# A change to a kernel

A Trainium2 kernel in raw Bass. Each change is traced through the code before it is run; then its result is given, and at the end why.

## The inputs

The reference program's inputs, by name, type and shape:

~~~text
L0_attn_x: float32 [16, 512, 128]
L0_attn_Wq: float32 [128, 128]
L0_attn_bq: float32 [128]
L0_attn_Wk: float32 [128, 128]
L0_attn_bk: float32 [128]
L0_attn_Wv: float32 [128, 128]
L0_attn_bv: float32 [128]
L0_attn_Wo: float32 [128, 128]
L0_attn_norm_w: float32 [8]
L0_ffn_in_proj_w: float32 [384, 128]
L0_ffn_in_proj_b: float32 [384]
L0_ffn_out_proj_w: float32 [128, 128]
L0_ffn_out_proj_b: float32 [128]
L0_ffn_ln1_g: float32 [128]
L0_ffn_ln1_b: float32 [128]
L0_ffn_ln2_g: float32 [128]
L0_ffn_ln2_b: float32 [128]
L0_ffn_wg: float32 [128, 8]
L0_ffn_w1: float32 [8, 128, 512]
L0_ffn_b1: float32 [8, 512]
L0_ffn_w2: float32 [8, 512, 128]
L0_ffn_b2: float32 [8, 128]
~~~

## The kernel

This version passes the check below. Parts that the changes do not touch are left out, as marked.

~~~python
from contextlib import ExitStack
import numpy as np
import concourse.bass as bass
from concourse import mybir
ALU = mybir.AluOpType
ACT = mybir.ActivationFunctionType
F32 = mybir.dt.float32
BF16 = mybir.dt.bfloat16
AX = mybir.AxisListType.X
P = 128
D = 128
LB, NS = 16, 512
# ... lines 13 to 20 left out
E, FF = 8, 512
# ... lines 22 to 30 left out
    def prev(self):
        return Batch(self.i, self.off - 1)
# ... lines 33 to 38 left out
class Signal:
    def __init__(self, sem, per):
        self.sem, self.per = sem, per
    def by(self, b, n=None):
        const = b.off * self.per + (self.per if n is None else n) + 1
# ... lines 44 to 121 left out
        squared = squared_attention_and_experts(nc, t, bank, everything)
        program(nc, lasting.enter_context(nc.Block()), prep, soft, squared)
def program(nc, block, prep, soft, squared):
    Turn, TURNS, AHEAD, LAST = squared.Turn, squared.TURNS, squared.AHEAD, squared.LAST
    two = range(2)
    b0 = Batch(0, 0)
# ... lines 128 to 130 left out
    def T(name):
        return Turn(b0, AHEAD, name)
# ... lines 133 to 162 left out
    def _(pe):
# ... lines 164 to 178 left out
        squared.pe_xT(b0, T("xT'"))
        soft.pe_step(s14)
        soft.v_s_banks_free(pe)
        for c in range(TT):
            squared.pe_qkv(b0, c, T(f"qkv'{c}"))
# ... lines 184 to 188 left out
        squared.pe_y1T(b0, T("y1T'"))
        squared.pe_logits(b0, T("lg'"))
        squared.pe_rank(b0, T("rank'"))
        soft.banks_free(pe)
        squared.scores_zeroed(pe)
        squared.pe_body(b0, TURNS)
        with pe.Fori(0, LASTB) as i:
            for o in (1, 2):
                squared.pe_body(Batch(i, o), TURNS)
        squared.pe_body(Batch(LASTB, 1), LAST)
    @block.scalar
    def _(act):
# ... lines 201 to 212 left out
        squared.act_xT(b0, T("xT'"))
# ... lines 214 to 222 left out
        squared.act_y1T(b0, T("y1T'"))
        squared.act_gate(b0)
        soft.memory_free(act)
        squared.act_body(b0, TURNS)
        with act.Fori(0, LASTB) as i:
            for o in (1, 2):
                squared.act_body(Batch(i, o), TURNS)
        squared.act_body(Batch(LASTB, 1), LAST)
    @block.gpsimd
    def _(pool):
# ... lines 233 to 244 left out
                soft.pool_step(Batch(i, o))
        s13, s14, s15, s16 = after_loop
        squared.pool_rstd(b0)
        soft.pool_step(s13)
        soft.pool_step(s14)
        soft.pool_step(s15)
        squared.pool_newton(b0)
        prep.tables_in(pool)
        squared.pool_cos(b0)
        soft.pool_step(s16)
        soft.memory_free(pool)
        squared.pool_body(b0, zero, before=False)
        with pool.Fori(0, LASTB) as i:
            for o in (1, 2):
                squared.pool_body(Batch(i, o), zero)
        last_b = Batch(LASTB, 1)
        squared.pool_body(last_b, zero, more=False)
        squared.pool_rstd2(last_b)
        squared.pool_gain(last_b)
    @block.vector
    def _(dve):
        prep.dve_zero()
        soft.zeros_in(dve)
        prep.first_in(dve)
        soft.dve_step(Batch(0, -3))
        prep.dve_column()
        soft.dve_step(Batch(0, -2))
        soft.dve_step(Batch(0, -1))
        prep.rest_in(dve)
        prep.dve_tables()
        prep.dve_experts()
        soft.dve_step(b0)
        with dve.Fori(0, IN_LOOP) as i:
            for o in (1, 2):
                soft.dve_step(Batch(i, o))
        s13, s14, s15, s16 = after_loop
        squared.dve_stats(b0)
        soft.dve_step(s13)
        squared.dve_xn(b0)
        soft.dve_step(s14)
        for c in range(TT):
            squared.dve_qkv(b0, c, T(f"qkv'{c}"))
        soft.dve_step(s15)
        squared.dve_ms(b0)
        prep.tables_in(dve)
        squared.dve_qn(b0)
        squared.dve_swap(b0)
        soft.dve_step(s16)
        squared.dve_rope(b0)
        squared.dve_qm(b0)
        squared.dve_zero_scores()
        squared.dve_gate(b0, T("lg'"))
        squared.dve_gate_sum(b0)
# ... lines 298 to 303 stand in the diff
                squared.dve_body(Batch(i, o), TURNS)
        last_b = Batch(LASTB, 1)
        squared.dve_body(last_b, LAST)
        squared.dve_ln2(last_b, Turn(last_b, LAST, "bias"))
        squared.dve_residual(last_b, Turn(last_b, LAST, "out"))
        squared.dve_norm2(last_b)
        squared.dve_out(last_b)
def preparation(nc, t, bank, m):
    opT, mexp, cpad, rope, nw, b2m, trig, b1T = (m[k] for k in ("opT", "mexp", "cpad", "rope", "nw", "b2m", "trig", "b1T"))
    pe, act, pool, dve = nc.tensor, nc.scalar, nc.gpsimd, nc.vector
    FC = FF // P
    sb, sem = m["sb"], m["sem"]
    w1T = sb("w1T", [P, E, FC, D])
    w2 = sb("w2", [P, E, FC, D])
    b1pad = sb("b1pad", [P, E, FC, TT * E])
    c32 = sb("c32", [TT * E, D])
    B_PB, B_C, B_M = bank[5], bank[5], bank[6:8]
    first_loaded, rest_loaded, experts_loaded = sem("first_loaded"), sem("rest_loaded"), sem("experts_loaded")
    b1pad_zeroed, rope_ready, b1pad_ready, pb_full, pb_ready = (
        sem(n) for n in ("b1pad_zeroed", "rope_ready", "b1pad_ready", "pb_full", "pb_ready"))
    m_full, m_read, c_full, c_ready, cpad_ready = (
        sem(n) for n in ("m_full", "m_read", "c_full", "c_ready", "cpad_ready"))
    early, *rest = m["loads"]
    rest += [(m["upper"][:], t["c_upper"]), (b2m[:], t["b2m"])]
    def act_loads():
        act.dma_start(*early).then_inc(first_loaded, 16)
        for to, src in rest:
            act.dma_start(to, src).then_inc(rest_loaded, 16)
        for e in range(0, E, 2):
            act.dma_start(w1T[:, e:e + 2], t["w1T"][:, e:e + 2]).then_inc(experts_loaded, 16)
            act.dma_start(w2[:, e:e + 2], t["w2"][:, e:e + 2]).then_inc(experts_loaded, 16)
    def first_in(eng):
        eng.wait_ge(first_loaded, 16)
    def rest_in(eng):
        eng.wait_ge(rest_loaded, 16 * len(rest))
    def pool_fill():
        nc.gpsimd.memset(m["mhalf"][:], -0.5)
        nc.gpsimd.memset(m["lneps"][:], LN_EPS)
        nc.gpsimd.memset(m["ones"][:], 1.0)
        nc.gpsimd.memset(m["eps"][:], RMS_EPS)
        nc.gpsimd.memset(m["carry"][:], 0.0)
    def pe_column():
        nc.tensor.matmul(B_PB[:, 0:1], opT[:], m["bcol"][:, 2:3], start=True, stop=True).then_inc(pb_full, 1)
    def dve_column():
        dve.wait_ge(pb_full, 1)
        nc.vector.tensor_tensor(m["pbcol"][:], B_PB[:, 0:1], m["bcol"][:, 3:4], ALU.add).then_inc(pb_ready, 1)
        dve.wait_ge(pb_ready, 1)
    def pe_experts():
        for e in range(E):
            if e % 2 == 0:
                pe.wait_ge(experts_loaded, 16 * E)
            if e >= 2:
# ... lines 356 to 392 left out
    phase = Phase()
    phase.act_loads = act_loads
    phase.first_in = first_in
    phase.rest_in = rest_in
    phase.pool_fill = pool_fill
    phase.pe_column = pe_column
    phase.dve_column = dve_column
    phase.pe_experts = pe_experts
    phase.dve_zero = dve_zero
    phase.dve_tables = dve_tables
    phase.dve_experts = dve_experts
    phase.tables_in = tables_in
    return phase
def softmax_attention(nc, t, bank, m):
# ... lines 407 to 421 left out
    xT = [sb(f"xT{i}", [P, TT * P]) for i in two]
# ... lines 423 to 447 left out
    s = {n: sig("a_" + n, per) for n, per in dict(
        stats=TT, mv=TT, veps=1, rstd=1, mr=1, nb=1, xn=TT, xT_full=1, xT=1, xb=1, q_full=1, q=1, k_full=1, k=HB, v_full=1, v=1,
# ... lines 450 to 466 left out
    def turn_x(b):
        pe.wait_ge(s["xn"].sem, s["xn"].by(b))
        pe.wait_ge(s["xT"].sem, s["xT"].by(b.prev()))
# ... lines 470 to 472 left out
    def project_qk(b):
        pe.wait_ge(s["xT"].sem, s["xT"].by(b))
        pe.wait_ge(s["q"].sem, s["q"].by(b.prev()))
        nc.tensor.matmul(B_Q[:], ipT[:, 0:D], xT[b.parity][:], start=True, stop=True).then_inc(s["q_full"].sem, 1)
        pe.wait_ge(s["k"].sem, s["k"].by(b.prev()))
        nc.tensor.matmul(B_K[:], ipT[:, D:2 * D], xT[b.parity][:], start=True, stop=True).then_inc(s["k_full"].sem, 1)
    def project_v(b):
        pe.wait_ge(s["v"].sem, s["v"].by(b.prev()))
        for c in range(TT):
            last = nc.tensor.matmul(B_V[:, c * D:(c + 1) * D], xT[b.parity][:, c * P:(c + 1) * P],
# ... lines 483 to 525 left out
    def copy_xT(b):
# ... lines 527 to 529 left out
        nc.scalar.activation(xT[b.parity][:], B_XT[:], ACT.Copy).then_inc(s["xT"].sem, 1)
    def copy_qk(b):
        act.wait_ge(s["q_full"].sem, s["q_full"].by(b))
        act.wait_ge(s["sc_full"].sem, s["sc_full"].by(b.prev()))
        nc.scalar.activation(qT[:], B_Q[:], ACT.Identity, bias=bcol[:, 0:1]).then_inc(s["q"].sem, 1)
        act.wait_ge(s["k_full"].sem, s["k_full"].by(b))
        for h in range(HB):
            r = slice(32 * h, 32 * h + 32)
            nc.scalar.activation(kTm[r, h, :], B_K[r, :], ACT.Identity, bias=bcol[r, 1:2]).then_inc(s["k"].sem, 1)
# ... lines 539 to 550 left out
    def norm(b):
        act.wait_ge(s["nb"].sem, s["nb"].by(b))
        act.wait_ge(s["xT_full"].sem, s["xT_full"].by(b.prev()))
        for c in range(TT):
            nc.scalar.activation(xn[:, c, :], xs[b.parity][:, c, :], ACT.Identity, bias=nb[:, c:c + 1],
                                 scale=rstd[:, c:c + 1]).then_inc(s["xn"].sem, 1)
    def norm1(b):
        act.wait_ge(s["nb1"].sem, s["nb1"].by(b))
        act.wait_ge(s["yg"].sem, s["yg"].by(b.prev()))
        for c in range(TT):
            nc.scalar.activation(yn[:, c, :], B_Y[b.parity][:, c * D:(c + 1) * D], ACT.Identity, bias=nb1[:, c:c + 1],
# ... lines 562 to 636 left out
    def copy_xb(b):
        dve.wait_ge(s["xT"].sem, s["xT"].by(b))
        dve.wait_ge(s["y_full"].sem, s["y_full"].by(b.next(-2)))
        nc.vector.tensor_scalar(xb[b.parity][:], xT[b.parity][:], pbcol[:], None, ALU.add).then_inc(s["xb"].sem, 1)
# ... lines 641 to 695 left out
    phase = Phase()
    phase.signals = [*s.values(), zeroed, *stored]
    phase.load = load
    phase.store = store
    phase.all_stored = all_stored
    phase.pe_step = pe_step
    phase.act_step = act_step
    phase.pool_step = pool_step
    phase.dve_step = dve_step
    phase.pool_zero = pool_zero
    phase.zeros_in = zeros_in
    phase.banks_free = banks_free
    phase.k_bank_free = k_bank_free
    phase.v_s_banks_free = v_s_banks_free
    phase.memory_free = memory_free
    return phase
def squared_attention_and_experts(nc, t, bank, m):
# ... lines 713 to 727 left out
    y1 = [sb(f"b_y1_{i}", [P, TT, D]) for i in two]
    y1T = [sb(f"y1T{i}", [P, TT * P]) for i in two]
    acc = [sb(f"acc{i}", [P, TT, D]) for i in two]
    z = sb("z", [P, TT, D])
    zg = sb("zg", [P, TT, D])
    zo = sb("zo", [P, TT, D])
    outs = [sb(f"outs{i}", [P, TT, D]) for i in two]
    sq = sb("sq", [P, TT, H2, DA])
    qn = sb("qn", [P, TT, H2, DA])
    t1 = sb("t1", [P, TT, H2, DA])
    t2 = sb("t2", [P, TT, H2, DA])
    qr = sb("qr", [P, TT, 2 * D])
    qT = sb("b_qT", [P, TT * P])
    qm = [sb(f"qm{i}", [P, GA, TT * P]) for i in two]
    qd = [sb(f"qd{i}", [P, TT, H2, DA + OFF - 1]) for i in two]
    vm = [sb(f"vm{i}", [P, TT, HA, 32]) for i in two]
    vrev = sb("vrev", [P, TT, D // 2])
    kg = [sb(f"kg{i}", [P, GA, TT * P]) for i in two]
    xs = [sb(f"b_xs{i}", [P, TT, D]) for i in two]
    stats, mv, rstd = sb("b_stats", [P, TT, 6]), sb("b_mv", [P, TT, 2]), sb("b_rstd", [P, TT])
    xn = sb("b_xn", [P, TT, D])
    res = [sb(f"res{i}", [P, TT, D]) for i in two]
    xT = sb("b_xT", [P, TT * P])
    qkv = [sb(f"qkv{i}", [P, TT, 3 * D]) for i in two]
    ms, lnv, r0, va, ra, rb, rc, rr = (sb(n, [P, TT, H2]) for n in ("ms", "lnv", "r0", "va", "ra", "rb", "rc", "rr"))
    zT = sb("zT", [P, TT * P])
    lg = sb("lg", [P, TT, E])
    top = sb("top", [P, TT])
    sh = sb("sh", [P, TT, E])
    ge = sb("ge", [P, TT, E])
    gs = sb("gs", [P, TT])
    gr = sb("gr", [P, TT])
    pick = sb("pick", [P, TT, E])
    best = sb("best", [P, TT])
    oh = sb("oh", [P, TT, E])
    ohb = sb("ohb", [P, TT, E], BF16)
    loc = sb("loc", [P, TT, E])
    keep = sb("keep", [P, TT, E])
    w = [sb(f"w{i}", [P, TT, E]) for i in two]
    wT = sb("wT", [TT * E, P])
    stats2, mv2, rstd2 = sb("stats2", [P, TT, 6]), sb("mv2", [P, TT, 2]), sb("rstd2", [P, TT])
    S_BANKS, G_BANKS, ST_A, ST_B, B_Z = bank[0:2], bank[2:5], bank[5], bank[6], bank[7]
    x_loaded = [sem(f"b_x_loaded{i}") for i in two]
    y_loaded = [sem(f"b_y_loaded{i}") for i in two]
    stored = [Signal(sem(f"b_stored{i}"), 0) for i in two]
    passed = sem("passed")
    zeroed = Signal(sem("b_zeroed"), 1)
    scores_zero = sem("scores_zero")
    alone = sem("b_alone")
    s = {n: Signal(sem("b_" + n), per) for n, per in dict(
        stats=TT, mv=TT, veps=1, rstd=1, xn=TT, xxn=1, res=1, xT=1, qkv=TT, qkv_used=1, vm=2 * TT, vrev=64, sq=1, ms=1, lnv=1, r0=1,
        va=1, ra=1, rb=1, rc=1, rr=1, qn=1, t1=TT, t2=2, qr=1, qd=2, qT=1, qm=GA, kg=GA, q_used=1,
        fk=TT - 1, fq=TT - 1, fqT=2 * (TT - 1), st_full=TT - 1, state=2 * (TT - 1),
# ... lines 781 to 788 stand in the diff
    MOVED = {"xT'": ("xT", 1, 1), "q'": ("qT", 1, 1), "k'": ("kg", GA, 1), "y1T'": ("y1T", 1, 1), "lg'": ("lg", 1, 1),
             "rank'": ("carry", 1, 1), "wT": ("wT", 1, 0), "bias": ("ym", 1, 0), "out": ("zo", 1, 0)}
    MOVED.update({f"qkv'{c}": ("qkv", c + 1, 1) for c in range(TT)})
    MOVED.update({f"fq{c}{h}": ("fqT", 2 * c - 1 + (h == "b"), 0) for c in range(1, TT) for h in "ab"})
    MOVED.update({f"y{c}{h}": ("acc", E * c + E // 2 * (1 + (h == "b")), 0) for c in range(TT) for h in "ab"})
    assert len(TURNS) % len(G_BANKS) == 0
    class Turn:
        def __init__(self, b, names, name):
            k = names.index(name)
            self.to = G_BANKS[k % len(G_BANKS)]
            if names is AHEAD:
                self.full = k + 1
# ... lines 801 to 807 stand in the diff
    xv = x.rearrange("b (c p) d -> b p c d", p=P)
    yv = y1_dram.rearrange("b (c p) d -> b p c d", p=P)
    ov = out.rearrange("b (c p) d -> b p c d", p=P)
    LASTB = NB // 2 - 1
    def turn_strips(b):
        sp.wait_ge(s["qkv"].sem, s["qkv"].by(b))
        for r in range(P // ST):
            a, z = ST * r, P - ST * (r + 1)
            sp.dma_start(vrev[z:z + ST, :, :], qkv[b.parity][a:a + ST, :, 2 * D + D // 2:3 * D]).then_inc(s["vrev"].sem, 16)
    def load_x(b):
        if not (isinstance(b.i, int) and b.number < 2):
            sp.wait_ge(s["res"].sem, s["res"].by(b.prev().prev()))
        sp.dma_start(xs[b.parity][:], xv[b.number]).then_inc(x_loaded[b.parity], 16)
    def load_y1(b):
        if not (isinstance(b.i, int) and b.number < 2):
            sp.wait_ge(s["acc"].sem, s["acc"].by(b.prev().prev(), TT * E - E + 1))
        sp.dma_start(y1[b.parity][:], yv[b.number]).then_inc(y_loaded[b.parity], 16)
    def store(b):
        sp.wait_ge(s["outs"].sem, s["outs"].by(b))
        sp.dma_start(ov[b.number], outs[b.parity][:]).then_inc(stored[b.parity].sem, 16)
    def all_stored():
        for o in two:
            sp.wait_ge(stored[o].sem, 16 * (NB // 2) + 1)
    def pe_xT(b, turn):
        pe.wait_ge(s["xn"].sem, s["xn"].by(b))
        pe.wait_ge(turn.prior.sem, turn.moved)
        to = turn.to
        for c in range(TT):
            last = nc.tensor.transpose(to[:, c * P:(c + 1) * P], xn[:, c, :], ident[:])
        last.then_inc(passed, 1)
    def pe_qkv(b, c, turn):
        pe.wait_ge(s["xT"].sem, s["xT"].by(b))
        pe.wait_ge(turn.prior.sem, turn.moved)
        to = turn.to
        nc.tensor.matmul(to[:, 0:3 * D], xT[:, c * P:(c + 1) * P], wqkvT[:], start=True, stop=True).then_inc(passed, 1)
    def pe_turn_qk(b, which, turn):
        pe.wait_ge(s["qr"].sem, s["qr"].by(b))
        pe.wait_ge(turn.prior.sem, turn.moved)
        to = turn.to
        for c in range(TT):
            last = nc.tensor.transpose(to[:, c * P:(c + 1) * P], qr[:, c, which * D:(which + 1) * D], ident[:])
        last.then_inc(passed, 1)
    def pe_scores(b, c, half):
        pe.wait_ge(s["qm"].sem, s["qm"].by(b))
        pe.wait_ge(s["kg"].sem, s["kg"].by(b))
        for rev in two:
            g = half + 2 * rev
            n = c * GA + 2 * half + rev
            if n >= 2:
                pe.wait_ge(s["pat"].sem, s["pat"].by(b, n - 1))
            else:
                pe.wait_ge(s["pat"].sem, s["pat"].by(b.prev()))
            to = S_BANKS[rev][:].rearrange("p (j q) -> p j q", j=GA)
# ... lines 861 to 865 left out
    def pe_fq(b, c, turns):
        pe.wait_ge(s["fq"].sem, s["fq"].by(b, c))
        for k in range(FB):
            turn = turns[k // 4]
            if k % 4 == 0:
                pe.wait_ge(turn.prior.sem, turn.moved)
                to = turn.to
            last = nc.tensor.transpose(to[:, k % 4 * P:(k % 4 + 1) * P], fq[(c + 1) % 2][:].rearrange("p h o i -> p (h o i)")[:, k * P:(k + 1) * P], ident[:])
            if k in (3, FB - 1):
                last.then_inc(passed, 1)
    def pe_state(b, c):
# ... lines 877 to 881 left out
        for k in range(FB):
            to = ST_A[:, k * P:(k + 1) * P] if k < 4 else ST_B[:, 0:P]
            last = nc.tensor.matmul(to, fk[c % 2][:].rearrange("p h o i -> p (h o i)")[:, k * P:(k + 1) * P],
                                    qkv[b.parity][:, c, 2 * D:3 * D], start=(c == 0 and k in (0, 4)), stop=(c == TT - 2),
# ... lines 886 to 906 left out
        pe.wait_ge(s["z"].sem, s["z"].by(b))
        pe.wait_ge(turn.prior.sem, turn.moved)
        to = turn.to
        for c in range(TT):
            last = nc.tensor.matmul(to[:, c * D:(c + 1) * D], zT[:, c * P:(c + 1) * P], woT[:], start=True, stop=True)
        last.then_inc(passed, 1)
    def pe_y1T(b, turn):
        pe.wait_ge(y_loaded[b.parity], b.i * 16 + 16 * (b.off // 2 + 1))
        pe.wait_ge(turn.prior.sem, turn.moved)
        to = turn.to
        for c in range(TT):
            last = nc.tensor.transpose(to[:, c * P:(c + 1) * P], y1[b.parity][:, c, :], ident[:])
        last.then_inc(passed, 1)
    def pe_logits(b, turn):
        pe.wait_ge(s["y1T"].sem, s["y1T"].by(b))
        pe.wait_ge(turn.prior.sem, turn.moved)
        to = turn.to
        for c in range(TT):
            last = nc.tensor.matmul(to[:, c * E:(c + 1) * E], y1T[b.parity][:, c * P:(c + 1) * P], wg[:], start=True, stop=True)
        last.then_inc(passed, 1)
    def pe_rank(b, turn):
        pe.wait_ge(s["ohb"].sem, s["ohb"].by(b))
        pe.wait_ge(turn.prior.sem, turn.moved)
        to = turn.to
        o2 = ohb[:].rearrange("p c e -> p (c e)")
        nc.tensor.matmul(to[:, 0:TT * E], upper[:], o2, start=True, stop=False, skip_group_check=True)
        for d in range(1, TT):
            nc.tensor.matmul(to[:, d * E:TT * E], ones[:], o2[:, 0:(TT - d) * E], start=False, stop=False, skip_group_check=True)
        for c in range(TT):
            last = nc.tensor.matmul(to[:, TT * E:(TT + 1) * E], ones[:], o2[:, c * E:(c + 1) * E], start=False, stop=(c == TT - 1),
                                    skip_group_check=True)
        last.then_inc(passed, 1)
    def pe_wT(b, turn):
        pe.wait_ge(s["w"].sem, s["w"].by(b))
        pe.wait_ge(turn.prior.sem, turn.moved)
        to = turn.to
        nc.tensor.transpose(to[0:TT * E, 0:P], w[b.parity][:].rearrange("p c e -> p (c e)"), ident[:]).then_inc(passed, 1)
    def pe_expert(b, c, half, turn):
        pe.wait_ge(turn.prior.sem, turn.moved)
        to = turn.to
        nc.tensor.matmul(to[:], y1T[b.parity][:, c * P:(c + 1) * P], mexp[:, half * 512:(half + 1) * 512], start=True, stop=True)\
            .then_inc(passed, 1)
    def pe_bias(b, turn):
        pe.wait_ge(s["wT"].sem, s["wT"].by(b))
        pe.wait_ge(turn.prior.sem, turn.moved)
        to = turn.to
        for c in range(TT):
            last = nc.tensor.matmul(to[:, c * D:(c + 1) * D], wT[:], cpad[:, c, :], start=True, stop=True)
        last.then_inc(passed, 1)
    def pe_body(b, names):
        def T(name):
            return Turn(b, names, name)
# ... lines 959 to 966 stand in the diff
        pe_scores(b, 1, 0)
        pe_expert(b, 0, 0, T("y0a"))
        pe_values(b, 0)
        pe_expert(b, 0, 1, T("y0b"))
        pe_scores(b, 1, 1)
        if more:
            pe_qkv(n, 0, T("qkv'0"))
            pe_qkv(n, 1, T("qkv'1"))
            pe_y1T(n, T("y1T'"))
        pe_fq(b, 2, (T("fq2a"), T("fq2b")))
        pe_state(b, 1)
        pe_scores(b, 2, 0)
        pe_expert(b, 1, 0, T("y1a"))
        if more:
            pe_qkv(n, 2, T("qkv'2"))
        pe_values(b, 1)
# ... lines 983 to 1005 stand in the diff
    def act_xT(b, turn):
        act.wait_ge(passed, turn.full)
        src = turn.to
        act.wait_ge(s["qkv"].sem, s["qkv"].by(b.prev()))
        nc.scalar.activation(xT[:], src[:], ACT.Copy).then_inc(s["xT"].sem, 1)
    def act_vm(b):
        act.wait_ge(s["qkv"].sem, s["qkv"].by(b))
        act.wait_ge(s["vrev"].sem, s["vrev"].by(b))
        for c in range(TT):
            for rev in two:
                to = bass.AP(vm[b.parity], (c * HA + rev * HA // 2) * 32, [[TT * HA * 32, P], [GA * 32, GA // 2], [32 + DA, GA], [1, DA]])
                src = vrev[:, c, :] if rev else qkv[b.parity][:, c, 2 * D:2 * D + D // 2]
                nc.scalar.activation(to, src.rearrange("p (g j d) -> p g j d", g=GA // 2, j=GA), ACT.Copy).then_inc(s["vm"].sem, 1)
    def act_square_qk(b):
        act.wait_ge(s["qkv"].sem, s["qkv"].by(b))
        act.wait_ge(s["ms"].sem, s["ms"].by(b.prev()))
        nc.scalar.activation(sq[:].rearrange("p c h d -> p c (h d)"), qkv[b.parity][:, :, 0:2 * D], ACT.Square).then_inc(s["sq"].sem, 1)
    def act_rsqrt(b):
        act.wait_ge(s["ms"].sem, s["ms"].by(b))
        act.wait_ge(s["rr"].sem, s["rr"].by(b.prev()))
        nc.scalar.activation(lnv[:], ms[:], ACT.Ln, bias=eps[:], scale=1.0 / DA).then_inc(s["lnv"].sem, 1)
        act.wait_ge(s["lnv"].sem, s["lnv"].by(b))
        nc.scalar.activation(r0[:], lnv[:], ACT.Exp, scale=-0.5).then_inc(s["r0"].sem, 1)
    def act_double(b):
        act.wait_ge(s["qr"].sem, s["qr"].by(b))
        src = qr[:].rearrange("p c (h d) -> p (c h) d", d=DA)
        to = qd[b.parity][:].rearrange("p c h d -> p (c h) d")
        nc.scalar.activation(to[:, :, 0:DA], src, ACT.Copy).then_inc(s["qd"].sem, 1)
        nc.scalar.activation(to[:, :, DA:DA + OFF - 1], src[:, :, 0:OFF - 1], ACT.Copy).then_inc(s["qd"].sem, 1)
    def act_qT(b, turn):
        act.wait_ge(passed, turn.full)
        act.wait_ge(s["qm"].sem, s["qm"].by(b.prev()))
        nc.scalar.activation(qT[:], turn.to[:], ACT.Copy).then_inc(s["qT"].sem, 1)
    def act_kg(b, turn):
        act.wait_ge(passed, turn.full)
        src = turn.to
        for g in range(GA):
            r = slice(32 * g, 32 * g + 32)
            nc.scalar.activation(kg[b.parity][r, g, :], src[r, :], ACT.Copy).then_inc(s["kg"].sem, 1)
    def act_square(b, c, half):
        for rev in two:
            g = half + 2 * rev
            n = c * GA + 2 * half + rev
            act.wait_ge(s["s_full"].sem, s["s_full"].by(b, n + 1))
            if n % GA == 0 and c >= 2:
                act.wait_ge(s["z_full"].sem, s["z_full"].by(b, c - 1))
            elif n % GA == 0:
                act.wait_ge(s["z_full"].sem, s["z_full"].by(b.prev(), TT - 1 + c))
            nc.scalar.activation(pat[c % 2][:, g * GA:(g + 1) * GA, :].rearrange("p j q -> p (j q)"), S_BANKS[rev][:],
                                 ACT.Square, scale=1.0 / DA).then_inc(s["pat"].sem, 1)
    def act_fqT(b, c, turns):
        for k, turn in enumerate(turns):
            act.wait_ge(passed, turn.full)
            src = turn.to
            if c == 3:
                act.wait_ge(s["z_full"].sem, s["z_full"].by(b, c - 1))
            else:
                act.wait_ge(s["z_full"].sem, s["z_full"].by(b.prev()))
            wide = 4 if k == 0 else FB - 4
            nc.scalar.activation(fqT[(c + 1) % 2][:, 4 * k:4 * k + wide, :].rearrange("p k q -> p (k q)"), src[:, 0:wide * P],
                                 ACT.Copy).then_inc(s["fqT"].sem, 1)
    def act_zT(b, c):
        act.wait_ge(s["z_full"].sem, s["z_full"].by(b, c + 1))
        act.wait_ge(s["zo"].sem, s["zo"].by(b.prev()))
        nc.scalar.activation(zT[:, c * P:(c + 1) * P], B_Z[:, 0:P], ACT.Copy).then_inc(s["z"].sem, 1)
    def act_y1T(b, turn):
        act.wait_ge(passed, turn.full)
        src = turn.to
        act.wait_ge(s["acc"].sem, s["acc"].by(b.prev().prev()))
        nc.scalar.activation(y1T[b.parity][:], src[:], ACT.Copy).then_inc(s["y1T"].sem, 1)
    def act_gate(b):
        act.wait_ge(s["sh"].sem, s["sh"].by(b))
        act.wait_ge(s["gs"].sem, s["gs"].by(b.prev()))
        nc.scalar.activation(ge[:], sh[:], ACT.Exp).then_inc(s["ge"].sem, 1)
    def act_wT(b, turn):
        act.wait_ge(passed, turn.full)
        src = turn.to
        act.wait_ge(s["ym"].sem, s["ym"].by(b.prev()))
        nc.scalar.activation(wT[:], src[0:TT * E, 0:P], ACT.Copy).then_inc(s["wT"].sem, 1)
    def act_body(b, names):
        def T(name):
            return Turn(b, names, name)
# ... lines 1088 to 1095 stand in the diff
        act_zT(b, 0)
        act_square(b, 1, 1)
        if more:
            act_y1T(n, T("y1T'"))
        act_fqT(b, 2, (T("fq2a"), T("fq2b")))
        act_square(b, 2, 0)
        act_zT(b, 1)
        if more:
            act_square_qk(n)
        act_square(b, 2, 1)
        act_fqT(b, 3, (T("fq3a"), T("fq3b")))
        if more:
            act_rsqrt(n)
            act_gate(n)
        act_square(b, 3, 0)
        if more:
            act_vm(n)
        act_zT(b, 2)
        act_square(b, 3, 1)
        if more:
            act_double(n)
            act_qT(n, T("q'"))
            act_kg(n, T("k'"))
        act_zT(b, 3)
    def pool_mask(b, c, zero):
        for n in range(GA):
            pool.wait_ge(s["pat"].sem, s["pat"].by(b, GA * c + n + 1))
            pool.sem_inc(alone, 1)
            half, rev = n // 2, n % 2
            g = half + 2 * rev
            heads = pat[c % 2][:, g * GA:(g + 1) * GA, :]
            if rev:
                last = nc.gpsimd.tensor_tensor(heads, heads, revmask[:].unsqueeze(1).broadcast_to([P, GA, P]), ALU.mult)
            else:
                last = nc.gpsimd.affine_select(out=heads, in_=heads, compare_op=ALU.is_ge, fill=zero, base=0,
                                               pattern=[[0, GA], [1, P]], channel_multiplier=-1)
            last.then_inc(s["masked"].sem, 1)
    def pool_rstd(b):
        pool.wait_ge(s["mv"].sem, s["mv"].by(b))
        pool.wait_ge(s["xn"].sem, s["xn"].by(b.prev()))
        nc.gpsimd.tensor_tensor(rstd[:], mv[:, :, 1], lneps[:], ALU.add).then_inc(s["veps"].sem, 1)
        pool.wait_ge(s["veps"].sem, s["veps"].by(b))
        nc.gpsimd.tensor_tensor(rstd[:], rstd[:], mhalf[:], ALU.pow).then_inc(s["rstd"].sem, 1)
    def pool_newton(b):
        pool.wait_ge(s["ms"].sem, s["ms"].by(b))
        pool.sem_inc(alone, 1)
        nc.gpsimd.tensor_scalar(va[:], ms[:], 1.0 / DA, RMS_EPS, ALU.mult, ALU.add).then_inc(s["va"].sem, 1)
        pool.wait_ge(s["r0"].sem, s["r0"].by(b))
        nc.gpsimd.tensor_tensor(ra[:], r0[:], r0[:], ALU.mult).then_inc(s["ra"].sem, 1)
        pool.wait_ge(s["va"].sem, s["va"].by(b))
        pool.wait_ge(s["ra"].sem, s["ra"].by(b))
        nc.gpsimd.tensor_tensor(rb[:], ra[:], va[:], ALU.mult).then_inc(s["rb"].sem, 1)
# ... lines 1148 to 1168 left out
    def pool_body(b, zero, more=True, before=True):
        n, p = b.next(), b.prev()
        if more:
            pool_rstd(n)
        if before:
            pool_rstd2(p)
        pool_mask(b, 0, zero)
        if before:
# ... lines 1177 to 1179 left out
        if more:
# ... lines 1181 to 1204 left out
    def dve_xn(b):
        dve.wait_ge(s["rstd"].sem, s["rstd"].by(b))
        dve.wait_ge(s["xT"].sem, s["xT"].by(b.prev()))
# ... lines 1208 to 1218 left out
    def dve_qkv(b, c, turn):
# ... lines 1220 to 1224 left out
        nc.vector.tensor_tensor(qkv[b.parity][:, c, :], src[:, 0:3 * D], bqkv[:], ALU.add).then_inc(s["qkv"].sem, 1)
# ... lines 1226 to 1229 left out
    def dve_qn(b):
        dve.wait_ge(s["rr"].sem, s["rr"].by(b))
        dve.wait_ge(s["qr"].sem, s["qr"].by(b.prev()))
        nc.vector.tensor_tensor(qn[:], qkv[b.parity][:, :, 0:2 * D].rearrange("p c (h d) -> p c h d", d=DA),
# ... lines 1234 to 1258 left out
    def dve_fk(b, c):
        dve.wait_ge(s["qd"].sem, s["qd"].by(b))
        if c == 2:
            dve.wait_ge(s["st_full"].sem, s["st_full"].by(b, 1))
        else:
            dve.wait_ge(s["st_full"].sem, s["st_full"].by(b.prev()))
        features(fk[c % 2], b, c, 1).then_inc(s["fk"].sem, 1)
    def dve_fq(b, c):
        dve.wait_ge(s["qd"].sem, s["qd"].by(b))
        if c == 3:
            dve.wait_ge(s["fqT"].sem, s["fqT"].by(b, 2))
        else:
            dve.wait_ge(s["fqT"].sem, s["fqT"].by(b.prev()))
        features(fq[(c + 1) % 2], b, c, 0).then_inc(s["fq"].sem, 1)
# ... lines 1273 to 1281 left out
    def dve_gate(b, turn):
        dve.wait_ge(passed, turn.full)
        src = turn.to
        dve.wait_ge(s["sh"].sem, s["sh"].by(b.prev()))
        nc.vector.tensor_copy(lg[:].rearrange("p c e -> p (c e)"), src[:, 0:TT * E]).then_inc(s["lg"].sem, 1)
        dve.wait_ge(s["lg"].sem, s["lg"].by(b))
        nc.vector.tensor_reduce(top[:], lg[:], AX, ALU.max).then_inc(s["top"].sem, 1)
        dve.wait_ge(s["top"].sem, s["top"].by(b))
        dve.wait_ge(s["ge"].sem, s["ge"].by(b.prev()))
        nc.vector.tensor_tensor(sh[:], lg[:], top[:].unsqueeze(2).broadcast_to([P, TT, E]), ALU.subtract).then_inc(s["sh"].sem, 1)
        dve.wait_ge(s["sh"].sem, s["sh"].by(b))
        nc.vector.scalar_tensor_tensor(out=pick[:], in0=sh[:], scalar=0.0, in1=first[:].unsqueeze(1).broadcast_to([P, TT, E]),
                                       op0=ALU.is_equal, op1=ALU.mult).then_inc(s["pick"].sem, 1)
        dve.wait_ge(s["pick"].sem, s["pick"].by(b))
        nc.vector.tensor_reduce(best[:], pick[:], AX, ALU.max).then_inc(s["best"].sem, 1)
        dve.wait_ge(s["best"].sem, s["best"].by(b))
        nc.vector.tensor_tensor(oh[:], pick[:], best[:].unsqueeze(2).broadcast_to([P, TT, E]), ALU.is_equal).then_inc(s["oh"].sem, 1)
        dve.wait_ge(s["oh"].sem, s["oh"].by(b))
        nc.vector.tensor_copy(ohb[:], oh[:]).then_inc(s["ohb"].sem, 1)
# ... lines 1301 to 1312 left out
        nc.vector.scalar_tensor_tensor(out=keep[:], in0=loc[:], scalar=float(CAP), in1=oh[:], op0=ALU.is_lt, op1=ALU.mult).then_inc(s["keep"].sem, 1)
        dve.wait_ge(s["keep"].sem, s["keep"].by(b))
        dve.wait_ge(s["gr"].sem, s["gr"].by(b))
        dve.wait_ge(s["acc"].sem, s["acc"].by(b.prev().prev()))
        nc.vector.tensor_tensor(w[b.parity][:], keep[:], gr[:].unsqueeze(2).broadcast_to([P, TT, E]), ALU.mult).then_inc(s["w"].sem, 1)
    def dve_expert(b, c, half, turn):
        dve.wait_ge(passed, turn.full)
        src = turn.to
        dve.wait_ge(s["w"].sem, s["w"].by(b))
        for k in range(E // 2):
            e = half * (E // 2) + k
            if e:
                dve.wait_ge(s["acc"].sem, s["acc"].by(b, c * E + e))
            else:
                dve.wait_ge(s["z2"].sem, s["z2"].by(b.prev()))
            prior = y1[b.parity][:, c, :] if e == 0 else acc[(e + 1) % 2][:, c, :]
            nc.vector.scalar_tensor_tensor(out=acc[e % 2][:, c, :], in0=src[:, k * D:(k + 1) * D], scalar=w[b.parity][:, c, e:e + 1], in1=prior,
                                           op0=ALU.mult, op1=ALU.add).then_inc(s["acc"].sem, 1)
    def dve_ln2(b, turn):
        dve.wait_ge(passed, turn.full)
        src = turn.to
        dve.wait_ge(s["acc"].sem, s["acc"].by(b))
        nc.vector.tensor_tensor(acc[0][:], acc[1][:], src[:].rearrange("p (c d) -> p c d", c=TT), ALU.add).then_inc(s["ym"].sem, 1)
        dve.wait_ge(s["ym"].sem, s["ym"].by(b))
        for c in range(TT):
            nc.vector.bn_stats(stats2[:, c, :], acc[0][:, c, :]).then_inc(s["stats2"].sem, 1)
        dve.wait_ge(s["stats2"].sem, s["stats2"].by(b))
        dve.sem_inc(alone, 1)
        for c in range(TT):
            nc.vector.bn_aggr(mv2[:, c, :], stats2[:, c, :]).then_inc(s["mv2"].sem, 1)
    def dve_norm2(b):
        dve.wait_ge(s["rstd2"].sem, s["rstd2"].by(b))
        dve.wait_ge(s["zg"].sem, s["zg"].by(b.prev()))
        for c in range(TT):
            nc.vector.tensor_scalar(z[:, c, :], acc[0][:, c, :], mv2[:, c, 0:1], rstd2[:, c:c + 1], ALU.subtract, ALU.mult).then_inc(s["z2"].sem, 1)
    def dve_residual(b, turn):
        dve.wait_ge(passed, turn.full)
        dve.wait_ge(s["outs"].sem, s["outs"].by(b.prev()))
        nc.vector.tensor_tensor(zo[:], turn.to[:].rearrange("p (c d) -> p c d", c=TT), res[b.parity][:], ALU.add).then_inc(s["zo"].sem, 1)
    def dve_out(b):
        dve.wait_ge(s["zg"].sem, s["zg"].by(b))
        dve.wait_ge(s["zo"].sem, s["zo"].by(b))
        done = b.i * 16 + 16 * (b.off // 2)
        if not isinstance(b.i, int) or done > 0:
            dve.wait_ge(stored[b.parity].sem, done + 1)
        nc.vector.tensor_tensor(outs[b.parity][:], zg[:], zo[:], ALU.add).then_inc(s["outs"].sem, 1)
    def dve_body(b, names, before=True):
        def T(name):
            return Turn(b, names, name)
        n, p, more = b.next(), b.prev(), names is TURNS
        if more:
            dve_stats(n)
# ... lines 1365 to 1372 stand in the diff
            dve_norm2(p)
        dve_state(b, 0)
        dve_fk(b, 1)
        dve_expert(b, 0, 0, T("y0a"))
        dve_fq(b, 2)
        if before:
            dve_out(p)
        dve_expert(b, 0, 1, T("y0b"))
        if more:
            dve_qkv(n, 0, T("qkv'0"))
            dve_qkv(n, 1, T("qkv'1"))
            dve_res(n)
        dve_state(b, 1)
        dve_expert(b, 1, 0, T("y1a"))
        if more:
            dve_qkv(n, 2, T("qkv'2"))
            dve_qkv(n, 3, T("qkv'3"))
        dve_fk(b, 2)
# ... lines 1391 to 1399 stand in the diff
            dve_swap(n)
# ... lines 1401 to 1414 stand in the diff
    phase.turn_strips = turn_strips
    phase.dve_zero_scores = dve_zero_scores
    phase.scores_zeroed = scores_zeroed
    phase.load_y1 = load_y1
    phase.store = store
    phase.all_stored = all_stored
    phase.pe_xT = pe_xT
    phase.pe_qkv = pe_qkv
    phase.pe_turn_qk = pe_turn_qk
    phase.pe_y1T = pe_y1T
    phase.pe_logits = pe_logits
    phase.pe_rank = pe_rank
    phase.pe_body = pe_body
    phase.act_xT = act_xT
    phase.act_vm = act_vm
    phase.act_square_qk = act_square_qk
    phase.act_rsqrt = act_rsqrt
    phase.act_double = act_double
    phase.act_qT = act_qT
    phase.act_kg = act_kg
    phase.act_y1T = act_y1T
    phase.act_gate = act_gate
    phase.act_body = act_body
    phase.pool_rstd = pool_rstd
    phase.pool_newton = pool_newton
    phase.pool_cos = pool_cos
    phase.pool_rstd2 = pool_rstd2
    phase.pool_gain = pool_gain
    phase.pool_body = pool_body
    phase.pool_zero = pool_zero
    phase.zeros_in = zeros_in
    phase.dve_stats = dve_stats
    phase.dve_xn = dve_xn
    phase.dve_res = dve_res
    phase.dve_qkv = dve_qkv
    phase.dve_ms = dve_ms
    phase.dve_qn = dve_qn
    phase.dve_swap = dve_swap
    phase.dve_rope = dve_rope
    phase.dve_qm = dve_qm
    phase.dve_gate = dve_gate
    phase.dve_gate_sum = dve_gate_sum
    phase.dve_rank = dve_rank
    phase.dve_ln2 = dve_ln2
# ... lines 1459 to 1464 stand in the diff
    phase.AHEAD = AHEAD
    phase.LAST = LAST
    return phase
def constants():
    pos = np.arange(NS, dtype=np.float32)
    inv = np.float32(1.0) / np.float32(10000.0) ** (np.arange(0, DA, 2, dtype=np.float32) / np.float32(DA))
    ang = np.outer(pos, inv.astype(np.float32)).astype(np.float32)
    ang = np.concatenate([ang, ang], -1)
    cos, sin = np.cos(ang), np.sin(ang)
    sin[:, 0::2] *= -1
    trig = np.stack([cos, sin]).reshape(2, TT, P, DA).transpose(2, 0, 1, 3)
    row, col = np.arange(P)[:, None], np.arange(P)[None, :]
    f = np.arange(FB * P)
    weight = np.array([1, 2, 2, 2, 1], np.float32)[(f // DA) % OFF] / DA ** 2
    featw = (f[:, None] // (OFF * DA) == col // DA) * weight[:, None]
    return {
        "ident": np.eye(P, dtype=np.float32),
        "trig": np.ascontiguousarray(trig, dtype=np.float32),
        "featw": np.ascontiguousarray(featw.reshape(FB, P, P).transpose(1, 0, 2), dtype=np.float32),
        "jmask": (row // DA % GA == np.arange(GA)[None, :]).astype(np.float32),
        "revmask": (P - ST - row // ST * ST + row % ST <= col).astype(np.float32),
        "blockmask": np.where(row // LB % 2 == np.arange(32)[None, :] // LB, 0.0, NEG).astype(np.float32),
        "upper": (row < col).astype(mybir.dt.np(BF16)),
        "first": np.broadcast_to(E - np.arange(E), (P, E)).astype(np.float32).copy(),
    }
_INS = ["attn_x", "attn_Wq", "attn_bq", "attn_Wk", "attn_bk", "attn_Wv", "attn_bv", "attn_Wo", "attn_norm_w",
        "ffn_in_proj_w", "ffn_in_proj_b", "ffn_out_proj_w", "ffn_out_proj_b", "ffn_ln1_g", "ffn_ln1_b",
        "ffn_ln2_g", "ffn_ln2_b", "ffn_wg", "ffn_w1", "ffn_b1", "ffn_w2", "ffn_b2"]
def laid_out(inputs):
    g = {n.split("_", 1)[1]: np.asarray(inputs["L0_" + n]) for n in _INS}
    fc = FF // P
    arrays = {
        "x": g["x"], "b2m": np.concatenate([np.tile(g["b2"], (TT, 1)), np.arange(TT * E)[:, None] // E == np.arange(TT)[None, :]], 1),
        "w1T": g["w1"].reshape(E, D, fc, P).transpose(3, 0, 2, 1), "w2": g["w2"].reshape(E, fc, P, D).transpose(2, 0, 1, 3),
    }
    parts = {
        "wqkvT": np.concatenate([g["Wq"].T, g["Wk"].T, g["Wv"].T], 1), "woT": g["Wo"].T,
        "ipT": g["in_proj_w"].T, "opT": g["out_proj_w"].T, "bcol": np.concatenate([g["in_proj_b"], g["out_proj_b"]]).reshape(4, P).T,
        "wg": g["wg"], "b1T": g["b1"].reshape(E, fc, P).transpose(2, 0, 1),
        "ln": np.concatenate([g["ln1_g"], g["ln1_b"], g["ln2_g"], g["ln2_b"]]), "bqkv": np.concatenate([g["bq"], g["bk"], g["bv"]]),
        "norm_w": g["norm_w"],
    }
    fixed = constants()
    arrays["c_upper"] = fixed.pop("upper")
    parts.update(fixed)
    for pack, rows in PACKS.items():
        if pack == "wide":
            arrays["pack_" + pack] = np.concatenate([parts[n] for n, _ in rows])
        else:
            arrays["pack_" + pack] = np.concatenate([parts[n].reshape(P, -1) for n, _ in rows], 1)
    return {n: np.ascontiguousarray(a) for n, a in arrays.items()}
SCRATCH = (("y1", (LB, NS, D)),)
# ... lines 1517 to 1528 left out
~~~

## The check

Each version is built for the chip and then run in the instruction-level simulator with its race detector on. The run must end, and the outputs must be finite and agree with the reference within bounds. A version can fail by a data race, a semaphore race, a deadlock, NaN or inf, wrong values, a read of memory that it has not written, or a refusal by the build. The simulator fills memory that was never written with NaN and refuses most reads of bytes that still belong to an earlier tile. The race detector takes semaphore waits and drains, with what follows from them, as order. Queue order serves between TensorE's matmuls and transposes, except in the row-tile case below; on another engine it does not order a compute instruction's write after an earlier compute instruction's read, whatever the distance. It also counts as data races, when nothing orders them, two engines on one PSUM bank and 32-partition quadrant, reads included; two matmuls from different row tiles of one tiling mode into one bank and quadrant; and two Pool instructions in which different Q7 cores both read or both write the same 16 partitions, the cores being counted from each operand's start partition. A wait on an engine's compute instruction covers its earlier compute instructions. Most reads of SBUF or PSUM bytes last written under another tensor's name are refused, padding included.

## Change 1, to the kernel above

~~~diff
--- before.py
+++ after.py
@@ -298,6 +298,8 @@
         squared.dve_rank(b0, T("rank'"))
         squared.dve_res(b0)
         soft.memory_free(dve)
+        squared.dve_fq(b0, 1)
+        squared.dve_fk(b0, 0)
         squared.dve_body(b0, TURNS, before=False)
         with dve.Fori(0, LASTB) as i:
             for o in (1, 2):
@@ -781,8 +783,8 @@
         s_full=HA, pat=HA, masked=HA, z_full=TT, z=TT, y1T=1, lg=1, top=1, sh=1, ge=1, gs=1, gr=1,
         pick=1, best=1, oh=1, ohb=1, loc=1, keep=1, w=1, carry=1, wT=1, acc=TT * E, ym=1,
         stats2=TT, mv2=TT, veps2=1, rstd2=1, z2=TT, zg=1, zo=1, outs=1).items()}
-    TURNS = ["wT", "fq1a", "fq1b", "xT'", "y0a", "y0b", "qkv'0", "qkv'1", "y1T'", "fq2a", "fq2b", "y1a", "qkv'2", "qkv'3", "y1b",
-             "lg'", "fq3a", "fq3b", "y2a", "y2b", "rank'", "y3a", "q'", "k'", "y3b", "bias", "out"]
+    TURNS = ["wT", "fq1a", "fq1b", "xT'", "y0a", "y0b", "qkv'0", "qkv'1", "y1T'", "fq2a", "fq2b", "y1a", "qkv'2", "qkv'3", "lg'",
+             "fq3a", "fq3b", "y1b", "y2a", "y2b", "rank'", "y3a", "q'", "y3b", "k'", "bias", "out"]
     AHEAD = ["xT'", "qkv'0", "qkv'1", "qkv'2", "qkv'3", "q'", "k'", "y1T'", "lg'", "rank'"]
     assert sorted(AHEAD) == sorted(n for n in TURNS if "'" in n)
     LAST = [n for n in TURNS if "'" not in n]
@@ -801,7 +803,10 @@
             else:
                 self.full = b.i * (2 * len(TURNS)) + b.off * len(TURNS) + len(AHEAD) + k + 1
             k -= len(G_BANKS)
-            before, of = (names[k], b if names is not AHEAD else b.prev()) if k >= 0 else (TURNS[k], b.prev())
+            if names is AHEAD:
+                before, of = (names[k], b.prev()) if k >= 0 else (TURNS[k], b.prev().prev())
+            else:
+                before, of = (names[k], b) if k >= 0 else (TURNS[k], b.prev())
             signal, n, ahead = MOVED[before]
             self.prior = s[signal]
             self.moved = self.prior.by(of.next() if ahead else of, n)
@@ -959,8 +964,8 @@
         n, more = b.next(), names is TURNS
         pe_scores(b, 0, 0)
         pe_wT(b, T("wT"))
+        pe_fq(b, 1, (T("fq1a"), T("fq1b")))
         pe_scores(b, 0, 1)
-        pe_fq(b, 1, (T("fq1a"), T("fq1b")))
         pe_state(b, 0)
         if more:
             pe_xT(n, T("xT'"))
@@ -983,23 +988,24 @@
         if more:
             pe_qkv(n, 3, T("qkv'3"))
         pe_scores(b, 2, 1)
-        pe_expert(b, 1, 1, T("y1b"))
         if more:
             pe_logits(n, T("lg'"))
         pe_fq(b, 3, (T("fq3a"), T("fq3b")))
+        pe_expert(b, 1, 1, T("y1b"))
         pe_state(b, 2)
         pe_scores(b, 3, 0)
         pe_expert(b, 2, 0, T("y2a"))
         pe_values(b, 2)
+        pe_expert(b, 2, 1, T("y2b"))
         pe_scores(b, 3, 1)
-        pe_expert(b, 2, 1, T("y2b"))
         if more:
             pe_rank(n, T("rank'"))
         pe_expert(b, 3, 0, T("y3a"))
         if more:
             pe_turn_qk(n, 0, T("q'"))
+        pe_expert(b, 3, 1, T("y3b"))
+        if more:
             pe_turn_qk(n, 1, T("k'"))
-        pe_expert(b, 3, 1, T("y3b"))
         pe_values(b, 3)
         pe_bias(b, T("bias"))
         pe_out(b, T("out"))
@@ -1088,8 +1094,8 @@
         n, more = b.next(), names is TURNS
         act_square(b, 0, 0)
         act_wT(b, T("wT"))
+        act_fqT(b, 1, (T("fq1a"), T("fq1b")))
         act_square(b, 0, 1)
-        act_fqT(b, 1, (T("fq1a"), T("fq1b")))
         if more:
             act_xT(n, T("xT'"))
         act_square(b, 1, 0)
@@ -1365,8 +1371,6 @@
         if before:
             dve_ln2(p, Turn(p, TURNS, "bias"))
             dve_residual(p, Turn(p, TURNS, "out"))
-        dve_fq(b, 1)
-        dve_fk(b, 0)
         if more:
             dve_xn(n)
         if before:
@@ -1391,9 +1395,8 @@
         dve_fq(b, 3)
         if more:
             dve_ms(n)
+            dve_gate(n, T("lg'"))
         dve_expert(b, 1, 1, T("y1b"))
-        if more:
-            dve_gate(n, T("lg'"))
         dve_state(b, 2)
         if more:
             dve_qn(n)
@@ -1401,14 +1404,17 @@
         dve_expert(b, 2, 0, T("y2a"))
         if more:
             dve_gate_sum(n)
+        dve_expert(b, 2, 1, T("y2b"))
+        if more:
             dve_rope(n)
-        dve_expert(b, 2, 1, T("y2b"))
-        if more:
             dve_rank(n, T("rank'"))
         dve_expert(b, 3, 0, T("y3a"))
         if more:
             dve_qm(n)
         dve_expert(b, 3, 1, T("y3b"))
+        if more:
+            dve_fq(n, 1)
+            dve_fk(n, 0)
     phase = Phase()
     phase.signals = [*s.values(), zeroed, *stored]
     phase.load_x = load_x
@@ -1459,6 +1465,8 @@
     phase.dve_residual = dve_residual
     phase.dve_norm2 = dve_norm2
     phase.dve_out = dve_out
+    phase.dve_fq = dve_fq
+    phase.dve_fk = dve_fk
     phase.dve_body = dve_body
     phase.Turn = Turn
     phase.TURNS = TURNS
~~~

### Trace

1. Hunks in order.
- Program: `dve_fq(b0, 1)` and `dve_fk(b0, 0)` before DVE's first body. They touch `fq[0]`, `fk[0]`, `qd`, signals `fq`, `fk`.
- `TURNS`: `y1b` goes behind `fq3b`, and `y3b` before `k'`. This moves G_BANKS slots and `passed` numbers.
- `Turn`: AHEAD entries with k < 0 look two batches back.
- `pe_body`: fq1 before scores(0,1), y1b after fq3, y2b before scores(3,1), y3b before `k'`.
- `act_body`: `act_fqT(b, 1)` before `act_square(b, 0, 1)`.
- `dve_body`: fq1/fk0 move from this batch's start to the previous body's end as `n`; gate goes before y1b, rope behind y2b.
- Exports of `dve_fq`, `dve_fk`.

2. Does PE issue in TURNS order? Numbering: wT0, fq1a1, fq1b2, xT'3, y0a4, y0b5, qkv'0 6, qkv'1 7, y1T'8, fq2a9, fq2b10, y1a11, qkv'2 12, qkv'3 13, lg'14, fq3a15, fq3b16, y1b17, y2a18, y2b19, rank'20, y3a21, q'22, y3b23, k'24, bias25, out26. The new `pe_body` emits lg', fq3, y1b, y2a, y2b, rank', y3a, q', y3b, k', bias, out. This agrees, with 27 entries, divisible by 3. `self.full` therefore names the right `passed` count for every reader. LAST filters to 17 entries in the same order as PE with `more` false.

3. Bank reuse: each turn waits for the mover of turn k-3. lg'14 waits y1a (`acc`); fq3a waits qkv'2; fq3b waits qkv'3; y1b waits lg' (`lg`); y2a waits fq3a (`fqT` 5); y2b waits fq3b (`fqT` 6); rank' waits y1b; y3a waits y2a; q' waits y2b; y3b waits rank' (`carry`); k' waits y3a; bias waits q' (`qT`); out waits y3b. The next batch's wT waits k': `of = b.prev()`, ahead, hence `kg.by(b, GA)`. Every wait is the mover of the same bank.

4. Do those waits form a cycle with DVE? y1b needs `lg`, and DVE now runs `dve_gate(n)` before `dve_expert(b, 1, 1)`; gate needs only lg', which PE issues before fq3 and y1b. y3b needs `carry`; `dve_rank(n)` precedes y3a on DVE. k' needs y3a, already done on DVE before `dve_qm`. `dve_qm` needs `qT`, hence q' on PE, which needs `qr` from rope and y2b; both precede it on DVE. DVE's y3b needs PE's y3b, which does not need k'. No cycle.

5. Prefix turns. For xT' in AHEAD, k = -3, now `TURNS[-3]` = k' with ahead set. With `b.prev()` the target would be `kg` of b0, which comes later than xT'. The new `b.prev().prev()` gives `of.next()` = Batch(0,-1): -4+4+1 = 1. The `+1` convention elsewhere (`done + 1`, `16 * (NB // 2) + 1`) makes 1 the initial level. For bias and out the sum comes to -2+1+1 = 0, which `by` raises to 1, also met; a lower sum already occurs in `s["acc"].by(b.prev().prev())` for b0, where it is -31 and is raised to 1 too.

6. Are b0's body turns safe after ten AHEAD turns? rank' (k = 9) and wT share G bank 0; wT's `kg.by(b0)` does not name rank'. Does anything else close it? `pe_wT` waits `s["w"]`, and that DVE instruction follows the rank reads in `dve_rank`; a wait covers earlier DVE instructions. fq1a reuses y1T' bank 1: PE waited `y1T` in `pe_logits`. fq1b reuses lg' bank 2, also covered through `w`.

7. Early `dve_fq(n, 1)` writes `fq[0]`, last written by fq(b,3) and read by PE's transposes. It waits `fqT.by(n.prev())` = all six of b; fqT(b,3) follows `passed` for fq3b, so PE's reads are complete. Could that wait block? `act_fqT(b, 3)` needs `z_full.by(b, 2)`, from values 1, issued by PE before fq3. No dependence on later DVE work.

8. `dve_fk(n, 0)` writes `fk[0]`, last used by `pe_state(b, 2)`. The wait `st_full.by(b)` is for all three states, so the read is complete. PE's state(b,2) precedes scores(3,0), and DVE's `dve_state(b, 2)` is earlier in the body. Signal counts: fq goes 1,2,3 then next batch 1; fk likewise, so order per signal is retained.

9. Who fills `qd` for n? `act_double(n)` after `act_square(b, 3, 1)` needs `qr(n)`. DVE's rope(n) precedes y3a and the new `dve_fq(n, 1)`. For b0, `act_body` doubles only `n`, so b0's doubling lies among the left-out prefix lines of ACT, before its `memory_free`. DVE's wait is met without DVE progress beyond rope(b0).

10. Can a later `act_double` overwrite `qd` too soon? It writes parity of n while batch b's features read the other parity. Features of the batch two back finished before rope(n) on DVE, and the `qr` wait covers them.

11. Moving k' behind y3b weakens one cover: DVE's y3b wait used to include PE's k' read of `qr`. Does rope(n) in the next body overwrite `qr` early? Before that DVE performs `dve_ln2`, whose `passed` wait for bias is past k' on the in-order PE. In the b0 body, without ln2, y0a's wait is past all AHEAD turns. Covered.

12. fq1 earlier on PE: it needs `ym` and `zo` of the previous batch. DVE's body now starts with stats(n), ln2(p), residual(p); those need bias and out of p, already issued. `act_fqT(b, 1)` waits `z_full.by(b.prev())`, values(p,3), already issued. scores(0,1) on PE waits only `pat` counts 1 and 2 from `act_square(b, 0, 0)`, which ACT does first. ACT's square(0,1) then finds scores(0,1) after fq1 on PE: same order, no cycle.

13. Pool: mask(b,0) needs square(0,1), which needs `zo(p)` but no mask of b. `pool_rstd2(p)` precedes the mask and needs ln2(p) and `z2` of the batch before p, which is earlier on DVE. Rope behind y2b needs PE's values(2), hence mask 2. The printed pool functions wait for `ms`, `r0`, `mv`; the full placement in 1181–1204 is left out, yet none printed needs `qr`.

14. End: the last full body performs fq1/fk0 for Batch(LASTB,1), and LAST skips the `more` block, so no surplus feature. For LAST, y0a waits wT, fq2b waits y0a, fq3b waits fq2b, y1b waits y1a, bias waits y2b and out waits y3a: all earlier and same bank.

15. DVE reorderings against itself: gate(n) before y1b touches `lg`, `sh`, `pick`, `oh`, none of them expert operands; y0a's `w.by(b)` wait already ordered rank(b)'s reads. Rope against y2b shares no buffer.

16. Weighing: no fault found. The riskiest new access is the early `fq[0]` write, closed by `dve.wait_ge(s["fqT"].sem, s["fqT"].by(b.prev()))`. Remaining doubt lies in left-out waits, such as `dve_rope` and Pool's order. The forecast is a pass.

Verdict before the run: it passes the check (chance of passing: 84 in 100).

### Result

The version passed the check.

## Why change 1 passed

A near version deadlocked:

~~~text
DeadlockException: Deadlock detected!
simulate(): machine quiescent with 13 timeline(s) still parked — deadlock:
  Core 0: PE waits for ACT, ACT waits for PE.
  The program has branches, so an instruction said to be still to come may never run.
  Core 0: PE is stuck at I-750 (Matmult, kernel.py:838): b_kg (Sem194) is 1 and must be >= 5. ACT I-2569 (Activation, kernel.py:1047) would add 1, but comes 34 instructions after I-2522, where ACT is stuck; 15 more instructions would add to it.
[cut]
~~~

From that version to this one:

~~~diff
--- before.py
+++ after.py
@@ -804,5 +804,8 @@
                 self.full = b.i * (2 * len(TURNS)) + b.off * len(TURNS) + len(AHEAD) + k + 1
             k -= len(G_BANKS)
-            before, of = (names[k], b if names is not AHEAD else b.prev()) if k >= 0 else (TURNS[k], b.prev())
+            if names is AHEAD:
+                before, of = (names[k], b.prev()) if k >= 0 else (TURNS[k], b.prev().prev())
+            else:
+                before, of = (names[k], b) if k >= 0 else (TURNS[k], b.prev())
             signal, n, ahead = MOVED[before]
             self.prior = s[signal]
~~~

The change moves `k'` to third from the end of `TURNS`. In the prefix, xT' has k = 0; after `k -= len(G_BANKS)` it is -3 and selects `TURNS[-3]`. In the earlier kernel that entry was `y3b`, whose `acc` target through `b.prev()` was -32 + 32 + 1 = 1, already met. It is now `k'`, whose MOVED entry carries ahead = 1, so `of.next()` adds a batch.

With `b.prev()` the target becomes `kg` of b0: 0 + 4 + 1 = 5. The near version's message shows exactly this: `b_kg` is 1 "and must be >= 5". PE's matmult is likely the first transpose of `pe_xT`, the AHEAD turn that selects `k'`. ACT can raise `b_kg` only in `act_kg`, later on its queue than the instruction where it is stuck, likely in the prefix behind PE's xT'.

The line `(TURNS[k], b.prev().prev())` under `if names is AHEAD` makes the target -4 + 4 + 1 = 1, the level the message shows. Body turns keep `b.prev()`, so wT still waits for the `k'` move of its own batch. The deciding rule comes from `by`, `MOVED` and `Turn` in the code; the message confirms it.

On a chip. No chip run of this version is shown, and a pass in the simulator leaves that open.

The trace in hindsight. The forecast was right, and step 5 decided it: it derived that `b.prev()` would target `kg` of b0, "which comes later than xT'", and that the new line gives 1. The near run confirms the first; its counter at 1, with this version's pass, bears out the second.

Step 12 is false in "waits only `pat` counts 1 and 2": `pe_scores` also waits `qm` and `kg` by b. scores(0,0) already waited for the same values, so the conclusion stands. Step 4 has the same slip in "gate needs only lg'": `dve_gate` also waits `sh` and `ge` by `b.prev()`, which belong to the batch before, so no cycle follows.

Steps 9, 13 and 15 rested partly on left-out lines: ACT's prefix doubling, Pool's order and the body of `dve_rope`. The pass settles these for the simulator.

To carry over. When a turn list is reordered and entries are picked by negative index, recompute which entry the prefix turns select, whether it is marked ahead, and the wait target that results.
